# A change to a kernel

A Trainium2 kernel in Tile. Each change is traced through the code before it is run; then its result is given, and at the end why.

## The inputs

From the reference program:

~~~python
kernel_name = 'mk_adj_preln_d4_adj_64_060e91'
~~~

The reference program's inputs, by name, type and shape:

~~~text
x: float32 [4096, 64]
adj: float32 [4096, 4096]
L0_gnn_W: float32 [64, 64]
L0_gnn_b: float32 [64]
L0_gnn_scale: float32 []
L0_gnn_Wq: float32 [64, 64]
L0_gnn_bq: float32 [64]
L0_gnn_scale_q: float32 []
L0_gnn_Wk: float32 [64, 64]
L0_gnn_bk: float32 [64]
L0_gnn_scale_k: float32 []
L0_gnn_att_bias: float32 []
L0_gnn_att_scale: float32 []
L1_gnn_weight: float32 [64, 64]
L1_gnn_bias: float32 [64]
L2_gnn_t: float32 [1]
L3_gnn_W: float32 [64, 128]
~~~

## The kernel

This version passes the check below. Parts that the changes do not touch are left out, as marked.

~~~python
from collections import deque
from contextlib import ExitStack
import concourse.bass as bass
import concourse.tile as tile
from concourse import mybir
from concourse.masks import make_identity
from concourse._compat import with_exitstack
F32 = mybir.dt.float32
BF16 = mybir.dt.bfloat16
FP8 = mybir.dt.float8e4
I16 = mybir.dt.int16
AF = mybir.ActivationFunctionType
ALU = mybir.AluOpType
AX = mybir.AxisListType
I32 = mybir.dt.int32
PSUM = bass.MemoryType.PSUM
N = 4096
D = 64
P = 128
NT = N // P
IB = 512
NIB = N // IB
CI = IB // P
CG = 2
NG = NT // CG
EPS = 1e-5
MAX_NEIGH = 100
V_B, V_BQK, V_BIAS, V_SC = 0, D, 3 * D, 4 * D
NV = 4 * D + 5
W_L, W_QK, W_1, W_X = 0, D, 3 * D, 4 * D
NW = 5 * D
@with_exitstack
def kernel_body(
    ctx: ExitStack,
    tc: tile.TileContext,
    x: bass.AP,
    adjt: bass.AP,
    vecs: bass.AP,
    wts: bass.AP,
    wnb: bass.AP,
    out: bass.AP,
):
    nc = tc.nc
    cpool = ctx.enter_context(tc.tile_pool(name="const", bufs=1))
    bias1 = cpool.tile([P, D], F32, name="bias1")
    nc.scalar.dma_start(out=bias1, in_=vecs[:, V_BIAS : V_BIAS + D].to_broadcast([P, D]))
# ... lines 47 to 65 stand in the diff
    nc.gpsimd.memset(tri, 1.0)
    nc.gpsimd.affine_select(
        out=tri,
        in_=tri,
        compare_op=ALU.is_gt,
        fill=0.0,
        base=0,
        pattern=[[-1, P]],
        channel_multiplier=1,
    )
    after = cpool.tile([P, P], BF16, name="after")
    rest = cpool.tile([P, P], BF16, name="rest")
    diag = tmp.tile([P, P], F32, name="diag")
    nc.vector.tensor_scalar(diag, ident, float(MAX_NEIGH * 128), None, ALU.mult)
    nc.vector.scalar_tensor_tensor(after, tri, -128.0, diag, ALU.mult, ALU.add)
    nc.vector.tensor_scalar(rest, after, -1.0, -128.0, ALU.mult, ALU.add)
    tpool.close()
    exp_s = cpool.tile([P, 3], F32, name="exp_s")
    nc.scalar.activation(exp_s, scal[:, 0:3], AF.Exp)
    att_a = cpool.tile([P, 1], F32, name="att_a")
    att_c = cpool.tile([P, 1], F32, name="att_c")
# ... lines 87 to 93 stand in the diff
    def over_rows(v, r):
        return v.unsqueeze(1).to_broadcast([P, r, v.shape[-1]])
    def model(general):
        sfx = "_g" if general else ""
        stack = ExitStack()
        def pool(name, bufs, on=stack, **kw):
            return on.enter_context(tc.tile_pool(name=name + sfx, bufs=bufs, **kw))
# ... lines 101 to 107 stand in the diff
        def get_mask(mp, ib):
            masks[ib] = mp.tile([P, NT, IB], FP8, name=f"mask{ib}{sfx}")
        def load_mask(ib, g):
            nc.gpsimd.dma_start(out=masks[ib][:, g * CG : (g + 1) * CG, :], in_=adjt[ib, g])
# ... lines 112 to 117 stand in the diff
            if not general:
                for g in range(NG):
# ... lines 120 to 127 stand in the diff
        pe = pool("pe_p", 2, pro_stack, space=PSUM)
        pa = pool("pa_p", 2, pro_stack, space=PSUM)
        v_sb = pro.tile([P, V_BIAS], F32, name="v_sb" + sfx)
        nc.scalar.dma_start(out=v_sb, in_=vecs[:, 0:V_BIAS].to_broadcast([P, V_BIAS]))
        def transposed(pool_, rows, t0, name):
            pt = pe.tile([P, IB], F32, tag="pe", name=f"pt_{name}{sfx}")
            for c in range(CI):
                nc.tensor.transpose(pt[:D, c * P : (c + 1) * P], rows[:, t0 + c, 0:D], ident)
            ht = pool_.tile([D, IB], F32, tag="ht", name=f"ht_{name}{sfx}")
            nc.scalar.copy(ht, pt[:D, :])
            return ht
        def layernorm_relu(pool_, xt, r, to):
            st = pool_.tile([P, r], F32, name="ln_st" + sfx)
            nc.vector.tensor_reduce(st, xt, AX.X, ALU.add)
            nc.vector.tensor_scalar(st, st, -1.0 / D, None, ALU.mult)
            xc = pool_.tile([P, r, D], F32, name="ln_xc" + sfx)
            nc.vector.tensor_tensor(xc, xt, bc(st, r), ALU.add)
            sq = pool_.tile([P, r, D], F32, name="ln_sq" + sfx)
            nc.vector.tensor_tensor(sq, xc, xc, ALU.mult)
            va = pool_.tile([P, r], F32, name="ln_va" + sfx)
            nc.vector.tensor_reduce(va, sq, AX.X, ALU.add)
            nc.vector.tensor_scalar(va, va, 1.0 / D, EPS, ALU.mult, ALU.add)
            nc.scalar.activation(va, va, AF.Sqrt)
            nc.vector.reciprocal(va, va)
            nc.vector.scalar_tensor_tensor(to, xc, 0.0, bc(va, r), ALU.max, ALU.mult)
        def lorentz(tag, t0, r, times, to):
            sq = pro.tile([P, r, D], F32, name=f"{tag}_sq{sfx}")
            nc.vector.tensor_tensor(sq, t0, t0, ALU.mult)
            rr = pro.tile([P, r], F32, name=f"{tag}_rr{sfx}")
            nc.vector.tensor_reduce(rr, sq[:, :, 1:D], AX.X, ALU.add)
            nc.vector.tensor_scalar(rr, rr, 1e-8, None, ALU.max)
            nc.vector.reciprocal(rr, rr)
            sg = pro.tile([P, r], F32, name=f"{tag}_sg{sfx}")
# ... lines 161 to 164 left out
            nc.vector.tensor_tensor(t2, tm, tm, ALU.mult)
            nc.vector.scalar_tensor_tensor(rr, t2, -1.0, rr, ALU.add, ALU.mult)
            nc.scalar.activation(rr, rr, AF.Sqrt)
            nc.vector.tensor_tensor(sq, t0, bc(rr, r), ALU.mult)
            to(tm, sq)
        h0 = pro.tile([P, NT, D], F32, name="h0" + sfx)
        layernorm_relu(pro, x_sb, NT, h0)
        t0 = pro.tile([P, NT, D], F32, name="t0" + sfx)
        for g in range(NT // CI):
            ht = transposed(pro2, h0, g * CI, f"h0_{g}")
            ph = pa.tile([P, CI, D], F32, tag="pa", name=f"ph_{g}{sfx}")
            for c in range(CI):
                nc.tensor.matmul(
                    ph[:, c, :], ht[:, c * P : (c + 1) * P], w_sb[:D, W_L : W_L + D],
                    start=True, stop=True,
                )
            nc.vector.tensor_tensor(
                t0[:, g * CI : (g + 1) * CI, :], ph, over_rows(v_sb[:, V_B : V_B + D], CI), ALU.add
            )
        def times_h(sg, tm):
            nc.vector.tensor_scalar(tm, sg, exp_s[:, 0:1], 1.1, ALU.mult, ALU.add)
        def to_h(tm, sc):
            nc.vector.tensor_copy(fb[:, :, 1:D], sc[:, :, 1:D])
            nc.vector.tensor_copy(fb[:, :, 0], tm)
        lorentz("h", t0, NT, times_h, to_h)
        t1 = pro.tile([P, NT, 2, D], F32, name="t1" + sfx)
        for g in range(NT // CI):
            ht = transposed(pro2, fb, g * CI, f"fb_{g}")
            ph = pa.tile([P, CI, 2 * D], F32, tag="pa", name=f"pqk_{g}{sfx}")
            for c in range(CI):
                nc.tensor.matmul(
                    ph[:, c, :], ht[:, c * P : (c + 1) * P], w_sb[:D, W_QK : W_QK + 2 * D],
                    start=True, stop=True,
                )
            nc.vector.tensor_tensor(
                t1[:, g * CI : (g + 1) * CI, :, :].rearrange("p c s d -> p c (s d)"), ph,
                over_rows(v_sb[:, V_BQK : V_BQK + 2 * D], CI), ALU.add,
            )
        kr = pro.tile([P, NT, D], F32, name="kr" + sfx)
        def times_qk(sg, tm):
            sg2 = sg.rearrange("p (t s) -> p t s", s=2)
            tm2 = tm.rearrange("p (t s) -> p t s", s=2)
            for s in range(2):
                nc.vector.tensor_scalar(
                    tm2[:, :, s], sg2[:, :, s], exp_s[:, 1 + s : 2 + s], 1.1, ALU.mult, ALU.add
                )
        def to_qk(tm, sc):
            tm2 = tm.rearrange("p (t s) -> p t s", s=2)
            sc2 = sc.rearrange("p (t s) d -> p t s d", s=2)
            nc.vector.tensor_copy(fa[:, :, 1:D], sc2[:, :, 0, 1:D])
            nc.vector.tensor_scalar(fa[:, :, 0], tm2[:, :, 0], -1.0, None, ALU.mult)
            nc.vector.tensor_copy(kr[:, :, 1:D], sc2[:, :, 1, 1:D])
            nc.vector.tensor_copy(kr[:, :, 0], tm2[:, :, 1])
        lorentz("qk", t1.rearrange("p t s d -> p (t s) d"), 2 * NT, times_qk, to_qk)
        for g in range(NT // 8):
            pt = pe.tile([P, 4, P], F32, tag="pe", name=f"pk_{g}{sfx}")
            for c in range(4):
                nc.tensor.transpose(
                    pt[:, c, :],
                    kr[:, (g * 4 + c) * 2 : (g * 4 + c) * 2 + 2, :].rearrange("p t d -> p (t d)"),
                    ident,
                )
            nc.scalar.copy(kt[:, g * 4 : (g + 1) * 4, :], pt)
        pro_stack.close()
# ... lines 229 to 244 stand in the diff
            for _ in range(3):
                nc.gpsimd.tensor_tensor(a, y, y, ALU.mult)
                nc.gpsimd.tensor_tensor(a, a, v, ALU.mult)
# ... lines 248 to 296 stand in the diff
        def block(ib):
            return slice(ib * CI, (ib + 1) * CI)
        def load(stream, ib, g, name):
            at = stream.tile([P, CG, IB], F32, tag="at", name=f"{name}_{ib}_{g}{sfx}")
# ... lines 301 to 318 stand in the diff
                )
# ... lines 320 to 361 stand in the diff
            for c in range(CG):
                half = slice(c * D, (c + 1) * D)
                nc.tensor.matmul(
# ... lines 365 to 371 stand in the diff
                nc.vector.tensor_tensor(att, ps, at, ALU.mult)
                nc.vector.tensor_scalar(mask, at, 0.0, None, ALU.not_equal, saturate=False)
            else:
                nc.vector.tensor_tensor(att, ps, mask, ALU.mult)
            return att
        def gather(acc, lhs, g, rhs):
            for c in range(CG):
                t = g * CG + c
                nc.tensor.matmul(
                    acc[c * D : (c + 1) * D, :], lhs[:, t, :], rhs[:, c, :],
                    start=(t == c), stop=(t == NT - CG + c), skip_group_check=True,
                )
        AHEAD = EARLY * NG
# ... lines 385 to 390 stand in the diff
                now = []
                for d in range(2):
                    if k + AHEAD + d < len(todo) and not general:
                        load_mask(*todo[k + AHEAD + d])
# ... lines 395 to 460 stand in the diff
                start=(t == NT - 1 and which is after), stop=True, skip_group_check=True,
            )
        def main_parts(s3, t):
            return s3[:, t, 0:2, :].rearrange("p k d -> p (k d)")
        def low_parts(acc, s3, pair):
            for c, (t, rhs) in enumerate(pair):
                nc.tensor.matmul(
                    acc[c * D : (c + 1) * D, :], s3[:, t, 2, :], rhs,
# ... lines 469 to 549 stand in the diff
                    gather(acc, rows32, g, load(stream2, ib, g, f"at{layer}"))
                return
            for t in ts:
                nc.tensor.matmul(
# ... lines 554 to 644 stand in the diff
                    for d in range(CG):
                        nc.tensor.matmul(
                            pd[:, c : c + 1], at[:, d, c * P : (c + 1) * P], one,
# ... lines 648 to 687 stand in the diff
def kernel(
    x, adj, L0_gnn_W, L0_gnn_b, L0_gnn_scale, L0_gnn_Wq, L0_gnn_bq, L0_gnn_scale_q,
    L0_gnn_Wk, L0_gnn_bk, L0_gnn_scale_k, L0_gnn_att_bias, L0_gnn_att_scale,
    L1_gnn_weight, L1_gnn_bias, L2_gnn_t, L3_gnn_W,
):
    import numpy as np
    import concourse.bacc as bacc
    from concourse.bass_utils import run_bass_kernel_spmd
    def arr(a):
        return np.asarray(a)
    vecs = [
        L0_gnn_b, L0_gnn_bq, L0_gnn_bk, L1_gnn_bias,
        L0_gnn_scale, L0_gnn_scale_q, L0_gnn_scale_k, L0_gnn_att_bias, L0_gnn_att_scale,
    ]
    w3 = arr(L3_gnn_W)
    wnb = np.zeros((D + 1, D + 1), w3.dtype)
    wnb[:D, :D] = w3[:, D:].T
    wnb[D, D] = 1
    arrays = {
        "x_dram": arr(x).reshape(NT, P, D).transpose(1, 0, 2),
        "adjt_dram": arr(adj).reshape(NIB, IB, NG, CG, P).transpose(0, 2, 4, 3, 1),
        "vecs_dram": np.concatenate([arr(v).reshape(-1) for v in vecs]).reshape(1, NV),
        "wts_dram": np.concatenate(
            [
                arr(L0_gnn_W).T, arr(L0_gnn_Wq).T, arr(L0_gnn_Wk).T,
                arr(L1_gnn_weight), w3[:, :D].T,
            ],
            axis=1,
        ),
        "wnb_dram": wnb,
    }
    arrays = {k: np.ascontiguousarray(v) for k, v in arrays.items()}
    nc = bacc.Bacc("TRN2", target_bir_lowering=False, num_devices=1)
    args = [
        nc.dram_tensor(k, v.shape, mybir.dt.from_np(v.dtype), kind="ExternalInput").ap()
        for k, v in arrays.items()
    ]
    args.append(nc.dram_tensor("out_dram", (P, NT, D), F32, kind="ExternalOutput").ap())
# ... lines 726 to 730 left out
~~~

## The check

Each version is built for the chip and then run in the instruction-level simulator with its race detector on. The run must end, and the outputs must be finite and agree with the reference within bounds. A version can fail by a data race, a semaphore race, a deadlock, NaN or inf, wrong values, a read of memory that it has not written, or a refusal by the build. The simulator fills memory that was never written with NaN and refuses most reads of bytes that still belong to an earlier tile. Tile gives a tile its slot at its first write; tiles of one tag take their slots in the order in which the code first writes them, while other ready work may be reordered; a deadlock over slots is found when the kernel is built.

## Change 1, to the kernel above

~~~diff
--- before.py
+++ after.py
@@ -47,19 +47,20 @@
     scal = cpool.tile([P, 5], F32, name="scal")
     nc.scalar.dma_start(out=scal, in_=vecs[:, V_SC : V_SC + 5].to_broadcast([P, 5]))
     w_sb = cpool.tile([P, NW], F32, name="w_sb")
-    wnb_sb = cpool.tile([P, D], F32, name="wnb_sb")
+    wxn_sb = cpool.tile([P, 2, D], F32, name="wxn_sb")
     for s in range(2):
         half = slice(s * D, (s + 1) * D)
         nc.scalar.dma_start(out=w_sb[half, :], in_=wts)
-        nc.scalar.dma_start(out=wnb_sb[half, :], in_=wnb[0:D, 0:D])
+        nc.scalar.dma_start(out=wxn_sb[half, 0, :], in_=wts[:, W_X : W_X + D])
+        nc.scalar.dma_start(out=wxn_sb[half, 1, :], in_=wnb[0:D, 0:D])
     one = cpool.tile([P, 1], F32, name="one")
     nc.vector.memset(one, 1.0)
-    unstep = cpool.tile([P, 1], F32, name="unstep")
-    nc.vector.memset(unstep, -1.0 / 128)
     eps = cpool.tile([P, 1], F32, name="eps")
     nc.vector.memset(eps, EPS)
     ident = cpool.tile([P, P], F32, name="ident")
     make_identity(nc, ident)
+    unstep = cpool.tile([P, 3], F32, name="unstep")
+    nc.vector.tensor_scalar(unstep, ident[:, 0 : 2 * 32 + 1 : 32], -1.0 / 128, None, ALU.mult)
     tpool = ExitStack()
     tmp = tpool.enter_context(tc.tile_pool(name="tmp", bufs=1))
     tri = tmp.tile([P, P], F32, name="tri")
@@ -87,7 +88,7 @@
     nc.vector.reciprocal(att_a, scal[:, 4:5])
     nc.vector.tensor_scalar(att_a, att_a, 2.0, None, ALU.mult)
     nc.vector.tensor_tensor(att_c, att_a, scal[:, 3:4], ALU.add)
-    odd = cpool.tile([P, NIB * NG], F32, name="odd")
+    odd = cpool.tile([P, NIB * NT], F32, name="odd")
     UNIT = 2.0 ** (127 - MAX_NEIGH)
     def bc(col, r):
         return col.unsqueeze(2).to_broadcast([P, r, D])
@@ -101,7 +102,7 @@
         main = pool("main", 1)
         x_sb = main.tile([P, NT, D], F32, name="x_sb" + sfx)
         fa = main.tile([P, NT, D], F32, name="fa" + sfx)
-        degs = main.tile([P, NT], F32, name="degs" + sfx)
+        rdegs = main.tile([P, NT], F32, name="rdegs" + sfx)
         nc.sync.dma_start(out=x_sb, in_=x)
         order0 = tuple(reversed(range(NIB)))
         masks = {}
@@ -112,6 +113,8 @@
         EARLY = 3
         parts = pool("parts", 1)
         s3a = parts.tile([P, NT, 3, D], BF16, name="s3a" + sfx)
+        epi = pool("epi", 1)
+        pm = pool("pm", 1, space=PSUM)
         mp0 = pool("mask_a", 1, side="right")
         for ib in order0[:EARLY]:
             get_mask(mp0, ib)
@@ -120,8 +123,8 @@
                     load_mask(ib, g)
         l0 = ExitStack()
         kpool = pool("kpool", 1, l0)
+        fb = kpool.tile([P, NT, D], F32, name="fb" + sfx)
         kt = kpool.tile([P, NT // 2, P], F32, name="kt" + sfx)
-        fb = kpool.tile([P, NT, D], F32, name="fb" + sfx)
         pro_stack = ExitStack()
         pro = pool("pro", 1, pro_stack, side="right")
         pro2 = pool("pro2", 2, pro_stack, side="right")
@@ -229,16 +232,36 @@
         mp1 = pool("mask_b", 1, side="right")
         for ib in order0[EARLY:]:
             get_mask(mp1, ib)
-        def thirds(epi, h, s3, rows, tag):
-            res = epi.tile([P, CI, D], F32, tag="res", name=f"res{tag}{sfx}")
+        def rows_tile(name, tag, on=epi, bufs=1, dtype=F32):
+            return on.tile([P, CI, D], dtype, tag=name, name=f"{name}{tag}{sfx}", bufs=bufs)
+        def small(name, tag):
+            return epi.tile([P, CI], F32, tag=name, name=f"{name}{tag}{sfx}")
+        def evacuated(ib, acc, layer, scale=1.0, vector=False):
+            asb = epi.tile([P, IB], F32, tag="asb", name=f"asb{layer}_{ib}{sfx}", bufs=3)
+            if vector:
+                nc.vector.tensor_scalar(asb, acc, scale, None, ALU.mult)
+            elif scale != 1.0:
+                nc.scalar.activation(asb, acc, AF.Copy, scale=scale)
+            else:
+                nc.scalar.copy(asb, acc)
+            return asb
+        def turned(asb, on, name, tag):
+            pt = on.tile([P, CI, P], F32, tag=name, name=f"pt{tag}{sfx}")
+            for c in range(CI):
+                nc.tensor.transpose(pt[:, c, :], asb[:, c * P : (c + 1) * P], ident)
+            return pt
+        def halves_summed(to, pt):
+            nc.vector.tensor_reduce(
+                to, pt.rearrange("p c (s d) -> p c d s", s=2), AX.X, ALU.add
+            )
+        def thirds(h, s3, rows, tag):
+            res = rows_tile("res", tag)
             nc.gpsimd.tensor_copy(s3[:, rows, 0, :], h)
             nc.gpsimd.tensor_tensor(res, h, s3[:, rows, 0, :], ALU.subtract)
             nc.gpsimd.tensor_copy(s3[:, rows, 1, :], res)
             nc.gpsimd.tensor_tensor(s3[:, rows, 2, :], res, s3[:, rows, 1, :], ALU.subtract)
-        def small(epi, name, tag):
-            return epi.tile([P, CI], F32, tag=name, name=f"{name}{tag}{sfx}")
-        def rsqrt(epi, v, tag):
-            y, a = small(epi, "rs_y", tag), small(epi, "rs_a", tag)
+        def rsqrt(v, tag):
+            y, a = small("rs_y", tag), small("rs_a", tag)
             nc.vector.tensor_scalar(
                 y.bitcast(I32), v.bitcast(I32), -0.5, 1597463007.0, ALU.mult, ALU.add
             )
@@ -248,49 +271,45 @@
                 nc.gpsimd.tensor_scalar(a, a, -0.5, 1.5, ALU.mult, ALU.add)
                 nc.gpsimd.tensor_tensor(y, y, a, ALU.mult)
             return y
-        def norm(epi, rows, st, h, tag, table):
-            nst = small(epi, "nst", tag)
-            nc.vector.tensor_scalar(nst, st, -1.0 / D, None, ALU.mult)
-            junk = epi.tile([P, CI, D], BF16, tag="junk", name=f"junk{tag}{sfx}")
-            va = small(epi, "va", tag)
-            for c in range(CI):
-                nc.scalar.activation(
-                    junk[:, c, :], x_sb[:, rows.start + c, :], AF.Square,
-                    bias=nst[:, c : c + 1], accum_out=va[:, c : c + 1],
-                )
-            yield
+        def norm(rows, h, tag, table):
+            xr = x_sb[:, rows, :]
+            st = small("st", tag)
+            nc.vector.tensor_reduce(st, xr, AX.X, ALU.add)
+            nc.vector.tensor_scalar(st, st, -1.0 / D, None, ALU.mult)
+            yield
+            xc = rows_tile("xc", tag)
+            nc.gpsimd.tensor_tensor(xc, xr, bc(st, CI), ALU.add)
+            yield
+            sq = rows_tile("sq", tag)
+            nc.scalar.activation(sq, xc, AF.Square)
+            yield
+            va = small("va", tag)
+            nc.vector.tensor_reduce(va, sq, AX.X, ALU.add)
             if table:
-                rs = small(epi, "rs", tag)
+                yield
+                rs = small("rs", tag)
                 nc.scalar.activation(rs, va, AF.Sqrt, bias=eps, scale=1.0 / D)
+                yield
                 nc.vector.reciprocal(rs, rs)
             else:
-                nc.gpsimd.tensor_scalar(va, va, 1.0 / D, EPS, ALU.mult, ALU.add)
-                rs = rsqrt(epi, va, "n" + tag)
-            yield
-            nb = small(epi, "nb", tag)
-            nc.vector.tensor_tensor(nb, nst, rs, ALU.mult)
-            yield
-            for c in range(CI):
-                nc.scalar.activation(
-                    h[:, c, :], x_sb[:, rows.start + c, :], AF.Relu,
-                    bias=nb[:, c : c + 1], scale=rs[:, c : c + 1],
-                )
-        def add_rows(epi, rows, y, by, tag):
-            st = small(epi, "st", tag)
-            for c in range(CI):
-                xr = x_sb[:, rows.start + c, :]
-                nc.vector.scalar_tensor_tensor(
-                    xr, y[:, c, :], by(c), xr, ALU.mult, ALU.add, accum_out=st[:, c : c + 1]
-                )
-            return st
+                nc.vector.tensor_scalar(va, va, 1.0 / D, EPS, ALU.mult, ALU.add)
+                rs = rsqrt(va, tag)
+                yield
+                yield
+            nc.vector.scalar_tensor_tensor(h, xc, 0.0, bc(rs, CI), ALU.max, ALU.mult)
+            yield
         jobs = deque()
-        def step(n=1):
-            for _ in range(n):
-                if jobs:
-                    try:
-                        next(jobs[0])
-                    except StopIteration:
-                        jobs.popleft()
+        def push(job, lag):
+            jobs.append([job, lag])
+        def step():
+            for job in list(jobs):
+                if job[0] is not None and next(job[0], jobs) is jobs:
+                    job[0] = None
+                job[1] -= 1
+                if job[1] > 0:
+                    break
+            while jobs and jobs[0][0] is None and jobs[0][1] <= 0:
+                jobs.popleft()
         def drain():
             while jobs:
                 step()
@@ -301,18 +320,17 @@
             nc.sync.dma_start(out=at, in_=adjt[ib, g])
             return at
         work = pool("work0", 1, l0)
-        epi0 = pool("epi0", 1, l0)
-        stream0 = pool("stream0", 2, l0) if general else None
+        stream0 = pool("stream0", 1, l0) if general else None
         pp = pool("pp0", 3, l0, space=PSUM)
         pa0 = pool("pa0", 1, l0, space=PSUM)
-        pe0 = pool("pe0", 1, l0, space=PSUM)
         qts = {}
         def queries(ib):
             qd = work.tile([P, CI, 2, D], F32, tag="qd", name=f"qd_{ib}{sfx}")
             for s in range(2):
                 nc.gpsimd.tensor_copy(qd[:, :, s, :], fa[:, block(ib), :])
-            yield
-            pt = pe0.tile([P, CI, P], F32, tag="pe", name=f"pq_{ib}{sfx}")
+            for _ in range(9):
+                yield
+            pt = pm.tile([P, CI, P], F32, tag="pr", name=f"pq_{ib}{sfx}")
             for c in range(CI):
                 nc.tensor.transpose(
                     pt[:, c, :], qd[:, c, :, :].rearrange("p s d -> p (s d)"), ident
@@ -320,42 +338,34 @@
             qt = work.tile([P, IB], F32, tag="qt", name=f"qt_{ib}{sfx}", bufs=2)
             nc.scalar.copy(qt, pt.rearrange("p c i -> p (c i)"))
             qts[ib] = qt
-        def rows0(ib, acc):
-            tag, epi = f"0_{ib}", epi0
+        def rows0(ib, asb):
+            tag = f"0_{ib}"
             rows = block(ib)
-            asb = epi.tile([P, IB], F32, tag="asb", name=f"asb{tag}{sfx}", bufs=1)
-            nc.scalar.copy(asb, acc)
-            yield
-            pt = pe0.tile([P, CI, P], F32, tag="pe", name=f"pr{tag}{sfx}")
-            for c in range(CI):
-                nc.tensor.transpose(pt[:, c, :], asb[:, c * P : (c + 1) * P], ident)
-            yield
-            low = epi.tile([P, CI, D], F32, tag="prod", name=f"low{tag}{sfx}", bufs=1)
-            nc.scalar.copy(low, pt[:, :, D : 2 * D])
-            sup = epi.tile([P, CI, D], F32, tag="sup", name=f"sup{tag}{sfx}")
-            nc.vector.tensor_tensor(sup, pt[:, :, 0:D], low, ALU.add)
-            yield
-            sq = epi.tile([P, CI, D], F32, tag="junk", name=f"sq{tag}{sfx}")
+            yield
+            yield
+            pt = turned(asb, pm, "pr", tag)
+            yield
+            sup = rows_tile("sup", tag)
+            halves_summed(sup, pt)
+            yield
+            sq = rows_tile("sq", tag)
             nc.scalar.activation(sq, sup, AF.Square)
-            inn = small(epi, "inn", tag)
-            nc.vector.tensor_reduce(inn, sq[:, :, 1:D], AX.X, ALU.add)
-            yield
-            nc.vector.tensor_tensor(inn, inn, sq[:, :, 0], ALU.subtract)
+            yield
+            inn = small("inn", tag)
+            nc.vector.tensor_reduce(inn, sq, AX.X, ALU.add)
+            nc.vector.scalar_tensor_tensor(inn, sq[:, :, 0], -2.0, inn, ALU.mult, ALU.add)
             nc.vector.scalar_tensor_tensor(inn, inn, -1.0, inn, ALU.mult, ALU.max)
             nc.vector.tensor_scalar(inn, inn, 1e-8, None, ALU.max)
-            rs = rsqrt(epi, inn, "i" + tag)
-            yield
-            yield
-            yield
-            st = add_rows(epi, rows, sup, lambda c: rs[:, c : c + 1], tag)
+            rs = rsqrt(inn, tag)
+            nc.gpsimd.tensor_tensor(sup, sup, bc(rs, CI), ALU.mult)
+            nc.gpsimd.tensor_tensor(x_sb[:, rows, :], x_sb[:, rows, :], sup, ALU.add)
+            yield
             yield
             h = fa[:, rows, :]
-            yield from norm(epi, rows, st, h, tag, False)
-            yield
-            thirds(epi, h, s3a, rows, tag)
+            yield from norm(rows, h, tag, False)
+            thirds(h, s3a, rows, tag)
             nc.gpsimd.tensor_tensor(
-                x_sb[:, rows, :], x_sb[:, rows, :],
-                over_rows(bias1, CI), ALU.add,
+                x_sb[:, rows, :], x_sb[:, rows, :], over_rows(bias1, CI), ALU.add
             )
         def scores(ib, g):
             ps = pp.tile([P, CG, IB], F32, tag="pp", name=f"ps_{ib}_{g}{sfx}")
@@ -365,7 +375,9 @@
                     ps[:, c, :], kt[half, g, :], qts[ib][half, :], start=True, stop=True
                 )
             nc.scalar.activation(ps, ps, AF.Sigmoid, bias=att_c, scale=att_a)
-            att = work.tile([P, CG, IB], F32, tag="att", name=f"att_{ib}_{g}{sfx}", bufs=2 if general else 4)
+            att = work.tile(
+                [P, CG, IB], F32, tag="att", name=f"att_{ib}_{g}{sfx}", bufs=2 if general else 3
+            )
             mask = masks[ib][:, g * CG : (g + 1) * CG, :]
             if general:
                 at = load(stream0, ib, g, "at0")
@@ -385,6 +397,7 @@
         with tc.manual_schedule():
             for _ in queries(order0[0]):
                 pass
+            asking = iter(())
             todo = [(ib, g) for ib in order0 for g in range(NG)]
             acc, late = None, []
             for k in range(0, len(todo) + 2, 2):
@@ -395,66 +408,84 @@
                     if k < len(todo):
                         now.append((*todo[k + d], scores(*todo[k + d])))
                     step()
+                    next(asking, None)
                 for ib, g, att in late:
                     if g == 0:
                         acc = pa0.tile([P, IB], F32, tag="pa", name=f"acc0_{ib}{sfx}")
                         if ib > 0:
-                            jobs.append(queries(ib - 1))
+                            asking = queries(ib - 1)
                     gather(acc, fb, g, att)
                     if g == NG - 1:
-                        jobs.append(rows0(ib, acc))
-                        step()
+                        push(rows0(ib, evacuated(ib, acc, 0)), 10)
                 late = now
-            drain()
+            if general:
+                drain()
         l0.close()
+        s3b = ck = None
+        if not general:
+            late_parts = pool("parts_b", 1)
+            s3b = late_parts.tile([P, NT, 3, D], BF16, name="s3b")
+            ck = pool("ck", 1)
         l1 = ExitStack()
-        late_parts = pool("parts_b", 1)
-        s3b = late_parts.tile([P, NT, 3, D], BF16, name="s3b" + sfx)
         work1 = pool("work1", 1, l1)
-        epi1 = pool("epi1", 1, l1)
-        stream1 = None if general else pool("stream1", 2, l1)
         pc = pool("pc", 1, l1, space=PSUM)
         pa1 = pool("pa1", 1, l1, space=PSUM)
-        pe1 = pool("pe1", 1, l1, space=PSUM)
-        def check_tile(k, stream):
-            ib, g = divmod(k, NG)
-            at = load(stream, ib, g, "atc")
-            flat = at.rearrange("p c i -> p (c i)")
+        checks = deque(() if general else range(NIB * NT))
+        def check():
+            if not checks:
+                return
+            k = checks.popleft()
+            ib, t = divmod(k, NT)
+            at = ck.tile([P, IB], F32, tag="ck", name=f"ck_{k}", bufs=4)
+            nc.sync.dma_start(out=at, in_=adjt[ib, t // CG][:, t % CG, :])
             nc.vector.scalar_tensor_tensor(
-                flat, flat, 0.0, flat, ALU.not_equal, ALU.not_equal, accum_out=odd[:, k : k + 1]
-            )
-        checks = deque(() if general else range(NIB * NG))
-        def check(stream):
-            if checks:
-                check_tile(checks.popleft(), stream)
-        def rows1(ib, asb, csb, lane):
-            tag, epi = f"1_{ib}", epi1
+                at, at, 0.0, at, ALU.not_equal, ALU.not_equal, accum_out=odd[:, k : k + 1]
+            )
+        def flagged(flag):
+            bad = small("bad", "")[:, 0:1]
+            nc.vector.tensor_reduce(bad, odd, AX.X, ALU.add)
+            yield
+            yield
+            pf = pm.tile([P, CI], F32, tag="pr", name="pf")
+            nc.tensor.matmul(pf[0:1, 0:1], bad, one, start=True, stop=True)
+            yield
+            nc.vector.tensor_scalar(flag, pf[0:1, 0:1], 1.0, None, ALU.min)
+        def rows1(ib, asb):
+            tag = f"1_{ib}"
             rows = block(ib)
-            pt = pe1.tile([P, CI, D], F32, tag="pr", name=f"pr{tag}{sfx}")
+            xr = x_sb[:, rows, :]
+            yield
+            pt = pm.tile([P, CI, D], F32, tag="pr", name=f"pr{tag}{sfx}")
             for c in range(CI):
                 nc.tensor.matmul(
                     pt[:, c, :], asb[:, c * P : (c + 1) * P], w_sb[:, W_1 : W_1 + D],
                     start=True, stop=True,
                 )
             yield
-            st = add_rows(epi, rows, pt, lambda c: 1.0, tag)
+            nc.vector.tensor_tensor(xr, xr, pt, ALU.add)
             yield
             h = fa[:, rows, :]
-            yield from norm(epi, rows, st, h, tag, True)
-            yield
-            thirds(epi, h, s3b, rows, tag)
-            nc.vector.scalar_tensor_tensor(
-                x_sb[:, rows, :], h, -0.1, x_sb[:, rows, :], ALU.mult, ALU.add
-            )
-            yield
-            if csb is not None:
-                pd = pe1.tile([P, CI], F32, tag="pd", name=f"pd_{ib}")
-                for c in range(CI):
-                    nc.tensor.matmul(
-                        pd[:, c : c + 1], csb[lane : lane + 1, c * P : (c + 1) * P], unstep[lane : lane + 1, :],
-                        start=True, stop=True,
-                    )
-                nc.vector.tensor_scalar(degs[:, rows], pd, 1.0, None, ALU.max)
+            yield from norm(rows, h, tag, True)
+            if not general:
+                thirds(h, s3b, rows, tag)
+            nc.vector.scalar_tensor_tensor(xr, h, -0.1, xr, ALU.mult, ALU.add)
+        csb = None
+        if not general:
+            csb = work1.tile([P, IB], F32, name="csb")
+            nc.gpsimd.memset(csb, 0.0)
+        def degrees_of(blocks):
+            yield
+            n = len(blocks)
+            pd = pm.tile([P, CI, n], F32, tag="pr", name=f"pd_{blocks[0]}")
+            for c in range(CI):
+                nc.tensor.matmul(
+                    pd[:, c, :], csb[:, c * P : (c + 1) * P], unstep[:, 0:n], start=True, stop=True
+                )
+            yield
+            rows = slice(blocks[0] * CI, (blocks[-1] + 1) * CI)
+            to = rdegs[:, rows].rearrange("p (s c) -> p s c", s=n)
+            nc.vector.tensor_scalar(to, pd.rearrange("p c s -> p s c"), 1.0, None, ALU.max)
+            nc.vector.reciprocal(rdegs[:, rows], rdegs[:, rows])
         def count(cnt, ib, t, which):
             nc.tensor.matmul(
                 cnt, which, masks[ib][:, t, :],
@@ -469,81 +500,92 @@
                     start=False, stop=False, skip_group_check=True,
                 )
         BATCH = 4
+        GROUPS = ((0, 1, 2), (3, 4, 5), (6, 7))
+        def relu(w, cnt, cols, vector):
+            if vector:
+                nc.vector.tensor_scalar(w[:, cols], cnt[:, cols], 0.0, None, ALU.max)
+            else:
+                nc.scalar.activation(w[:, cols], cnt[:, cols], AF.Relu)
+        def weights(blocks, cnts, t):
+            ws = []
+            whole, left, right = slice(0, IB), slice(0, IB // 2), slice(IB // 2, IB)
+            for s, (cnt, ib) in enumerate(zip(cnts, blocks)):
+                w = work1.tile([P, IB], I16, tag=f"w{s}", name=f"w_{ib}_{t}{sfx}", bufs=BATCH + 1)
+                if len(blocks) == 3 and s < 2:
+                    relu(w, cnt, whole, s == 1)
+                else:
+                    relu(w, cnt, left, False)
+                    relu(w, cnt, right, True)
+                ws.append(w.bitcast(BF16))
+            return ws
         with tc.manual_schedule():
-            for blocks in ((0, 1, 2), (3, 4, 5), (6, 7)):
+            accs = {}
+            def products(blocks, t, ws):
+                if t == NT - 1:
+                    for s, ib in enumerate(blocks):
+                        accs[ib] = pa1.tile([P, IB], F32, tag=f"pa{s}", name=f"acc1_{ib}{sfx}")
+                for ib, w in zip(blocks, ws):
+                    nc.tensor.matmul(
+                        accs[ib], main_parts(s3a, t), w, start=(t == NT - 1), stop=False,
+                        skip_group_check=True,
+                    )
+                if t == 0:
+                    for s, ib in enumerate(blocks):
+                        push(rows1(ib, evacuated(ib, accs[ib], 1, UNIT, s == 1)), 7)
+                    if general:
+                        drain()
+            late = None
+            for blocks in GROUPS:
                 cnts = [
                     pc.tile([P, IB], F32, tag=f"pc{s}", name=f"cnt_{ib}{sfx}")
                     for s, ib in enumerate(blocks)
                 ]
-                accs, lows, late = None, [], None
-                def products(t, ws):
-                    for acc, w in zip(accs, ws):
-                        nc.tensor.matmul(
-                            acc, main_parts(s3a, t), w, start=(t == NT - 1), stop=False,
-                            skip_group_check=True,
-                        )
-                    lows.append((t, ws))
+                lows = []
                 for t in reversed(range(NT)):
                     for cnt, ib in zip(cnts, blocks):
                         count(cnt, ib, t, after)
-                    ws = []
-                    for s, (cnt, ib) in enumerate(zip(cnts, blocks)):
-                        w = work1.tile(
-                            [P, IB], I16, tag=f"w{s}", name=f"w_{ib}_{t}{sfx}", bufs=BATCH + 2
-                        )
-                        if s == 1:
-                            nc.vector.tensor_scalar(w, cnt, 0.0, None, ALU.max)
-                        else:
-                            nc.scalar.activation(w, cnt, AF.Relu)
-                        ws.append(w.bitcast(BF16))
+                    ws = weights(blocks, cnts, t)
                     if late is not None:
-                        if accs is None:
-                            accs = [
-                                pa1.tile([P, IB], F32, tag=f"pa{s}", name=f"acc1_{ib}{sfx}")
-                                for s, ib in enumerate(blocks)
-                            ]
                         products(*late)
                     for cnt, ib in zip(cnts, blocks):
                         if t > 0 or not general:
                             count(cnt, ib, t, rest)
+                    if t == 0 and not general:
+                        for s, cnt in enumerate(cnts):
+                            lane = slice(32 * s, 32 * s + 1)
+                            if s == 1:
+                                nc.vector.tensor_copy(csb[lane, :], cnt[lane, :])
+                            else:
+                                nc.scalar.copy(csb[lane, :], cnt[lane, :])
+                        push(degrees_of(blocks), 3)
+                    lows.append((t, ws))
                     if len(lows) == BATCH:
-                        for s, acc in enumerate(accs):
+                        for s, ib in enumerate(blocks):
                             for b in range(0, BATCH, 2):
-                                low_parts(acc, s3a, [(u, ws_[s]) for u, ws_ in lows[b : b + 2]])
-                        lows.clear()
-                    late = (t, ws)
-                    if t % 3:
-                        check(stream1)
+                                low_parts(accs[ib], s3a, [(u, ws_[s]) for u, ws_ in lows[b : b + 2]])
+                        lows = []
+                    late = (blocks, t, ws)
+                    if len(blocks) == 3 or t % 2:
+                        check()
                     step()
-                products(*late)
-                for s, acc in enumerate(accs):
-                    for b in range(0, BATCH, 2):
-                        low_parts(acc, s3a, [(u, ws_[s]) for u, ws_ in lows[b : b + 2]])
-                csb = None
-                if not general:
-                    csb = epi1.tile([P, IB], F32, tag="csb", name=f"csb_{blocks[0]}")
-                for s, (ib, acc) in enumerate(zip(blocks, accs)):
-                    if not general:
-                        lane = slice(32 * s, 32 * s + 1)
-                        nc.scalar.copy(csb[lane, :], cnts[s][lane, :])
-                    asb = epi1.tile([P, IB], F32, tag="asb", name=f"asb1_{ib}{sfx}", bufs=3)
-                    if s == 1:
-                        nc.vector.tensor_scalar(asb, acc, UNIT, None, ALU.mult)
-                    else:
-                        nc.scalar.activation(asb, acc, AF.Copy, scale=UNIT)
-                    jobs.append(rows1(ib, asb, csb, 32 * s))
-            if general:
-                drain()
-            if not general:
-                drain()
+            products(*late)
         l1.close()
         l2 = ExitStack()
         epi2 = pool("epi2", 1, l2)
-        f2 = pool("f2", 1, l2)
-        fb = f2.tile([P, NT, D], F32, name="fb2" + sfx)
-        stream2 = pool("stream2", 2, l2)
-        pa2 = pool("pa2", 3, l2, space=PSUM)
-        pe2 = pool("pe2", 1, l2, space=PSUM)
+        stream2 = own_sb = v_sb3 = None
+        if general:
+            stream2 = pool("stream2", 2, l2)
+            own_sb = epi2.tile([P, NT, D], F32, name="own" + sfx)
+            v_sb3 = epi2.tile([P, NT, D], F32, name="v3" + sfx)
+        pa2 = pool("pa2", 4, l2, space=PSUM)
+        pm2 = pool("pm2", 1, l2, space=PSUM)
+        beats = [0]
+        def beat():
+            step()
+            beats[0] += 1
+            check()
+            if beats[0] % 6 == 0:
+                check()
         def products23(acc, ib, ts, s3, rows32, layer):
             if general:
                 for g in range(NG):
@@ -554,91 +596,94 @@
                     acc, main_parts(s3, t), masks[ib][:, t, :],
                     start=(t == 0), stop=False, skip_group_check=True,
                 )
-                if t % 2:
-                    step()
+                if t % 4 == 3:
+                    beat()
             for t in ts[::2]:
                 low_parts(acc, s3, [(u, masks[ib][:, u, :]) for u in (t, t + 1)])
-        def sums(layer, s3, rows32, done):
+                if t % 8 == 6:
+                    beat()
+        def sums(layer, s3, rows32, done, lead, split):
             def start(ib, ts):
                 acc = pa2.tile([P, IB], F32, tag="pa", name=f"acc{layer}_{ib}{sfx}")
                 products23(acc, ib, ts, s3, rows32, layer)
                 return acc
-            first, rest_ = list(range(24)), list(range(24, NT))
-            begun = {} if general else {ib: start(ib, first) for ib in range(2)}
-            if not general:
-                for ib, acc in begun.items():
-                    products23(acc, ib, rest_, s3, rows32, layer)
-                    done(ib, acc)
+            if general:
+                lead = 0
+            begun = [start(ib, list(range(split))) for ib in range(lead)]
             for ib in range(NIB):
-                if ib not in begun:
-                    done(ib, start(ib, list(range(NT))))
-                for _ in range(4):
-                    check(stream2)
-        def rows2(ib, acc):
-            tag, epi = f"2_{ib}", epi2
+                if ib < lead:
+                    acc = begun[ib]
+                    products23(acc, ib, list(range(split, NT)), s3, rows32, layer)
+                else:
+                    acc = start(ib, list(range(NT)))
+                done(ib, acc)
+                if general:
+                    drain()
+        def rows2(ib, asb):
+            tag = f"2_{ib}"
             rows = block(ib)
-            h = fa[:, rows, :]
-            asb = epi.tile([P, IB], F32, tag="asb", name=f"asb{tag}{sfx}", bufs=2)
-            nc.scalar.copy(asb, acc)
-            yield
-            pt = pe2.tile([P, CI, 2, D], F32, tag="pr", name=f"pr{tag}{sfx}")
-            for c in range(CI):
-                nc.tensor.transpose(
-                    pt[:, c, :, :].rearrange("p s d -> p (s d)"), asb[:, c * P : (c + 1) * P], ident
-                )
-            yield
-            prod = epi.tile([P, CI, 2, D], F32, tag="prod", name=f"prod{tag}{sfx}", bufs=2)
-            for s in range(2):
-                nc.vector.tensor_tensor(prod[:, :, s, :], pt[:, :, s, :], h, ALU.mult)
-            outer = small(epi, "inn", tag)
+            xr, h = x_sb[:, rows, :], fa[:, rows, :]
+            yield
+            yield
+            pt = turned(asb, pm2, "pt", tag)
+            yield
+            prod = epi2.tile([P, CI, 2, D], F32, tag="prod", name=f"prod{tag}{sfx}")
+            nc.vector.tensor_tensor(
+                prod, pt.rearrange("p c (s d) -> p c s d", s=2),
+                h.unsqueeze(2).to_broadcast([P, CI, 2, D]), ALU.mult,
+            )
+            yield
+            outer = small("inn", tag)
             nc.vector.tensor_reduce(
                 outer, prod.rearrange("p c s d -> p c (s d)"), AX.X, ALU.add
             )
             nc.vector.tensor_scalar(outer, outer, -0.01, 1.0, ALU.mult, ALU.add)
             yield
-            st = small(epi, "st", tag)
+            nc.gpsimd.tensor_tensor(xr, xr, bc(outer, CI), ALU.add)
+            yield
+            h3 = rows_tile("sup", tag)
+            yield from norm(rows, h3, tag, True)
+            pt = pm2.tile([P, CI // 2, P], F32, tag="ph", name=f"ph{tag}{sfx}")
+            for c in range(CI // 2):
+                nc.tensor.transpose(
+                    pt[:, c, :], h3[:, 2 * c : 2 * c + 2, :].rearrange("p c d -> p (c d)"), ident
+                )
+            yield
+            ht = epi2.tile([P, CI // 2, P], F32, tag="ht", name=f"ht{tag}{sfx}")
+            nc.scalar.copy(ht, pt)
+            yield
+            pn = pm2.tile([P, CI, 2, D], F32, tag="pt", name=f"pn{tag}{sfx}")
             for c in range(CI):
-                xr = x_sb[:, rows.start + c, :]
-                nc.scalar.activation(
-                    xr, xr, AF.Identity, bias=outer[:, c : c + 1], accum_out=st[:, c : c + 1]
-                )
-            yield
-            h3 = fb[:, rows, :]
-            yield from norm(epi, rows, st, h3, tag, True)
-            yield
-            thirds(epi, h3, s3a, rows, tag)
-        def rows3(ib, acc):
-            tag, epi = f"3_{ib}", epi2
+                half = slice(c % 2 * D, (c % 2 + 1) * D)
+                nc.tensor.matmul(
+                    pn[:, c, :, :].rearrange("p s d -> p (s d)"), ht[half, c // 2, :],
+                    wxn_sb[half, :, :].rearrange("p s d -> p (s d)"), start=True, stop=True,
+                )
+            yield
+            own = (own_sb if general else fa)[:, rows, :]
+            nc.scalar.copy(own, pn[:, :, 0, :])
+            v = v_sb3[:, rows, :] if general else rows_tile("v", tag, epi2)
+            nc.scalar.copy(v, pn[:, :, 1, :])
+            yield
+            if not general:
+                thirds(v, s3a, rows, tag)
+        def rows3(ib, asb):
+            tag = f"3_{ib}"
             rows = block(ib)
-            asb = epi.tile([P, IB], F32, tag="asb", name=f"asb{tag}{sfx}", bufs=2)
-            nc.scalar.copy(asb, acc)
-            pt = pe2.tile([P, IB], F32, tag="pr", name=f"ph{tag}{sfx}")
-            for c in range(CI):
-                nc.tensor.transpose(pt[:D, c * P : (c + 1) * P], fb[:, rows.start + c, :], ident)
-            ht = epi.tile([D, IB], F32, tag="ht", name=f"ht{tag}{sfx}", bufs=2)
-            nc.scalar.copy(ht, pt[:D, :])
-            yield
-            pn = pe2.tile([P, 2, CI, D], F32, tag="pn", name=f"pn{tag}{sfx}")
-            for c in range(CI):
-                cols = slice(c * P, (c + 1) * P)
-                nc.tensor.matmul(
-                    pn[:, 0, c, :], ht[:, cols], w_sb[:D, W_X : W_X + D], start=True, stop=True
-                )
-                nc.tensor.matmul(pn[:, 1, c, :], asb[:, cols], wnb_sb, start=True, stop=True)
-            yield
-            rdeg = small(epi, "inn", tag)
-            nc.vector.reciprocal(rdeg, degs[:, rows])
-            own = epi.tile([P, CI, D], F32, tag="sup", name=f"own{tag}{sfx}")
-            nc.scalar.copy(own, pn[:, 0, :, :])
-            y = epi.tile([P, CI, D], F32, tag="y", name=f"y{tag}{sfx}", bufs=2)
-            for c in range(CI):
-                nc.vector.scalar_tensor_tensor(
-                    y[:, c, :], pn[:, 1, c, :], rdeg[:, c : c + 1], own[:, c, :], ALU.mult, ALU.add
-                )
+            yield
+            yield
+            pt = turned(asb, pm2, "pt", tag)
+            yield
+            y = rows_tile("y", tag, epi2, 2)
+            halves_summed(y, pt)
+            nc.vector.tensor_tensor(y, y, bc(rdegs[:, rows], CI), ALU.mult)
+            yield
+            own = (own_sb if general else fa)[:, rows, :]
+            nc.vector.tensor_tensor(y, y, own, ALU.add)
             nc.vector.scalar_tensor_tensor(y, y, 0.0, x_sb[:, rows, :], ALU.max, ALU.add)
             nc.sync.dma_start(out=out[:, rows, :], in_=y)
         def degrees(ib):
-            pd = pe2.tile([P, CI], F32, tag="pr", name=f"pdg_{ib}")
+            pd = pm2.tile([P, CI], F32, tag="pt", name=f"pdg_{ib}")
             for g in range(NG):
                 at = load(stream2, ib, g, "atd")
                 for c in range(CI):
@@ -648,40 +693,31 @@
                             start=(g == 0 and c == 0 and d == 0), stop=(g == NG - 1 and d == CG - 1),
                             skip_group_check=True,
                         )
-            nc.vector.tensor_scalar(degs[:, block(ib)], pd, 1.0, None, ALU.max)
+            to = rdegs[:, block(ib)]
+            nc.vector.tensor_scalar(to, pd, 1.0, None, ALU.max)
+            nc.vector.reciprocal(to, to)
         flag = None
         with tc.manual_schedule():
             def done2(ib, acc):
-                jobs.append(rows2(ib, acc))
-                step()
-                if general:
-                    drain()
+                push(rows2(ib, evacuated(ib, acc, 2)), 8)
             def done3(ib, acc):
-                jobs.append(rows3(ib, acc))
-                step()
-                if general:
-                    drain()
-            sums(2, s3b, fa, done2)
-            drain()
+                nonlocal flag
+                push(rows3(ib, evacuated(ib, acc, 3)), 1)
+                if ib == NIB - 2 and not general:
+                    while checks:
+                        check()
+                    flag = cpool.tile([1, 1], I32, name="flag")
+                    push(flagged(flag), 1)
+            sums(2, s3b, fa, done2, 3, 24)
             if general:
                 for ib in range(NIB):
                     degrees(ib)
-            sums(3, s3a, fb, done3)
-            if not general:
-                while checks:
-                    check(stream2)
-                bad = epi2.tile([P, 1], F32, tag="bad", name="bad")
-                nc.vector.tensor_reduce(bad, odd, AX.X, ALU.add)
-                pf = pe2.tile([P, CI], F32, tag="pr", name="pf")
-                nc.tensor.matmul(pf[0:1, 0:1], bad, one, start=True, stop=True)
-                flag = cpool.tile([1, 1], I32, name="flag")
-                nc.vector.tensor_scalar(flag, pf[0:1, 0:1], 1.0, None, ALU.min)
+            sums(3, s3a, v_sb3, done3, 3, 28)
             drain()
         l2.close()
         stack.close()
         return flag
-    flag = cpool.tile([1, 1], I32, name="flag")
-    nc.vector.memset(flag, 1)
+    flag = model(False)
     any_odd = nc.values_load(flag[0:1, 0:1], min_val=0, max_val=1)
     with tc.If(any_odd > 0):
         model(True)
~~~

### Trace

**Step 1. Hunks in order.**
- Constants: `wxn_sb` [P,2,D] replaces `wnb_sb`; `unstep` becomes three columns of `ident` scaled; `odd` grows to 256 columns.
- `rdegs` replaces `degs`. `epi` and `pm` (PSUM, 1 buf) now last the whole model, and `fb` moves before `kt`.
- Helpers: `evacuated`, `turned`, `halves_summed`, a new `norm`, and a lagged job list.
- Layer 0: `queries` and `rows0` share tag "pr". The last `rows0` is no longer drained.
- Layer 1: four-deep `ck`, `csb` in `work1`, `degrees_of`, w bufs 5, products carried across groups.
- Layers 2 and 3: `pm2` tags "pt" and "ph"; `rows2` multiplies by `wxn_sb` in halves; `rows3` is shorter.
- End: `flag = model(False)`, so the fast path runs.

**Step 2. SBUF space in bytes.**
- cpool is about 4352, main 16512, s3a 12288, masks 8 x 16384 = 131072, epi 6144 + 4 x 1024 + 7 x 32 = 10464.
- Layer 0 adds kpool 16384 and work 2048 + 4096 + 12288 = 18432, total 209504.
- Layer 1 instead adds s3b 12288, ck 8192, csb 2048 and w 15 x 1024 = 15360, total 212576.
- The Trainium skill gives about 208 KiB usable, which is 212992. That leaves a few hundred bytes, so it fits.
- The general path trades one `att` buffer for one `stream0` buffer of 4096, an equal sum.

**Step 3. PSUM banks.** Layer 0: pp0 3 x 2, pa0 1, pm 1 = 8. Layer 1: 3 + 3 + 1 = 7. Layer 2: 4 + 2 + 1 = 7. The prologue holds 2 + 2 + 1. All fit.

**Step 4. Can tag "pr" deadlock in layer 0?** `push(rows0(...), 10)` comes after the steps of its trip. `rows0` fills `pt` on advance 3 and reads it on advance 4. `asking` is set after step 2, so its tenth `next`, which writes and reads its own `pt`, falls at step 12. The next scores need `qts` after step 14. The first block gives 12 calls, and ten suffice. No overlap.

**Step 5. The undrained `rows0(0)`.** It needs 14 advances. Layer 1 steps once per t from 31, so `thirds` on rows 0..3 is issued at t=18, before t=3 reads them. Its tiles are in `epi`, `pm`, `fa` and `x_sb`, none closed by `l0.close()`.

**Step 6. Layer 1 slots.** At t=27 the live w tiles are 31..28 (28 awaits `products`) and 27, within five. `accs` for a new group are made at its t=30 trip, after the old ones were evacuated at t=31. `rows1` uses "pr" on advances 2 and 3, and its successor starts on advance 7, so they stay apart. `degrees_of` lags by 3 and is apart too. The columns of `unstep` pick partitions 0, 32 and 64 of `csb`, where the copies went; other rows are zero from the memset.

**Step 7. Is `csb` read after its pool closes?** The last `push(degrees_of(blocks), 3)` gets one step, reaching only the first `yield`. Then `l1.close()` runs, and the matmul on `csb[:, c * P : (c + 1) * P]` is issued on the first beat of layer 2. `csb` belongs to `work1`, inside `l1`. The first `epi2` tile, `prod`, is written only on advance 4 of `rows2(0)`, more than 27 beats later, so the bytes are intact at the read. Whether the builder objects to a tile of a closed pool is not settled by printed lines. A possible fault, left open.

**Step 8. Readiness of s3b and s3a.** Three starts of 24 give 9 beats each, 27 in all. `rows1(7)` ends near beat 17, before t=24 is read. In layer 3, `rows2(6)` was pushed 12 beats earlier and its advance 17 is the fifth beat. The matmul on t=24 follows the sixth. `rows2(7)` ends at beat 17, before t=28 at beat 30. Order holds, narrowly.

**Step 9. Tags in `rows2` and `rows3`.** `rows2` holds "pt" on advances 3-4 and 15-16. Where the lag of 8 sets the spacing, as from `rows2(0)` to `rows2(3)`, a successor's advance 3 is advance 10, and the one after that lands on 17. `rows3` jobs are pushed two beats apart and hold "pt" for steps 35-36, 37-38 and 39-40. `asb` has three buffers; the fourth layer-2 one is taken at beat 18, after earlier reads. A cycle is unlikely.

**Step 10. Matmuls into `pn`.** Lines: `half = slice(c % 2 * D, (c % 2 + 1) * D)`, then `pn[:, c, :, :]` from `ht[half, c // 2, :]` and `wxn_sb[half, :, :]`.
- c=0 contracts partitions 0..63, row tile 0. c=1 contracts 64..127, row tile 64. c=2 and c=3 repeat.
- `pn` is [P,4,2,64] F32, 2048 bytes per partition, one bank. All four write partitions 0..127.
- The Trainium skill's PSUM page says two TensorE writes from different row tiles of one tiling mode into one bank x quadrant collide, and software must order them. Matmuls of different row groups run concurrently.
- Does anything separate c=0 from c=1? They stand back to back on the tensor queue with no reader between. The generated synchronisation leaves two tensor writes to queue order, which does not cover differing row tiles. Disjoint columns do not help, because the bank is the unit.
- By contrast, `scores` gives each half its own bank: `ps[:, c, :]` spans 2 KiB. `gather` contracts all 128 rows and varies only the column tile.
This stays unclosed: an unordered bank access in every fast-path `rows2`.

**Step 11. Arithmetic and flag.** `inn` as full sum minus 2 sq0 equals the old form. Applying `wnb` before the aggregation is linear, and the reciprocal degree comes after it. All 256 columns of `odd` are written before `flagged` reduces them. `flag` is assigned through `nonlocal`.

**Step 12. Weighing.** Space, slots and values close. Two places remain. The row-tile pair in `pn` occurs on every schedule of the fast path and nothing orders it. The `csb` read after `l1.close()` comes earlier but touches intact bytes and is only possible. The forecast is a PSUM bank conflict between c=0 and c=1 in `rows2`, with doubt over whether the detector reports two writes of the same engine.

Verdict before the run: it fails with a data race (chance of passing: 42 in 100).

### Result

The version failed with a data race.

~~~text
PsumBankConflict: PSUM bank conflict (core 0): PE WRITE(pn2_0_4858) and the earlier PE WRITE(pn2_0_4858) both use PSUM bank 5, partitions 0-31, and nothing orders them: the earlier instruction is PE instruction #3287 and engine PE is only synchronized with PE instructions through #3262. PSUM collision: two Tensor Engine matmuls from different row tiles (stationary operands at SBUF partitions 0 and 64, tiling mode 64x128) write the same PSUM bank quadrant (partitions 0-127 and 0-127) without ordering. The PE array runs different row tiles of one tiling mode concurrently; on trn2 this is NRT error 1004 (PSUM_COLLISION) at 4 or more fp32 columns per matmul and silently wrong sums at 1-2 columns.
Prior Instruction I-4859 :  PE Matmult wait:S[Activation_49]>=410 out=[dt.float32@pn2_0_4858_set:[[512, 128], [1, 128]]] in=[dt.float32@wxn_sb_63_set:[[128, 64], [1, 128]], dt.float32@ht2_0_4841_set:[[256, 64], [1, 128]]] start_tensor_calc=True stop_tensor_calc=True tile_size=(64, 128) tile_position=(0, 0) 
Current Instruction I-4860 :  PE Matmult wait:S[DMAHW6_49]>=16 out=[dt.float32@pn2_0_4858_set+128:[[512, 128], [1, 128]]] in=[dt.float32@wxn_sb_63_set+8192:[[128, 64], [1, 128]], dt.float32@ht2_0_4841_set+16384:[[256, 64], [1, 128]]] start_tensor_calc=True stop_tensor_calc=True tile_size=(64, 128) tile_position=(64, 0) 
~~~

## Trying a fix

Step 10 found this: I-4859 at tile_position (0, 0) and I-4860 at (64, 0) are c=0 and c=1 of `rows2(0)`, both writing `pn2_0_4858` in bank 5. Each row half needs its own bank, and step 3 leaves one free.

~~~diff
--- before.py
+++ after.py
@@ -653,16 +653,21 @@
             nc.scalar.copy(ht, pt)
             yield
-            pn = pm2.tile([P, CI, 2, D], F32, tag="pt", name=f"pn{tag}{sfx}")
+            pns = [
+                pm2.tile([P, CI // 2, 2, D], F32, tag=key, name=f"{key}_n{tag}{sfx}")
+                for key in ("pt", "pn")
+            ]
             for c in range(CI):
                 half = slice(c % 2 * D, (c % 2 + 1) * D)
                 nc.tensor.matmul(
-                    pn[:, c, :, :].rearrange("p s d -> p (s d)"), ht[half, c // 2, :],
+                    pns[c % 2][:, c // 2, :, :].rearrange("p s d -> p (s d)"), ht[half, c // 2, :],
                     wxn_sb[half, :, :].rearrange("p s d -> p (s d)"), start=True, stop=True,
                 )
             yield
             own = (own_sb if general else fa)[:, rows, :]
-            nc.scalar.copy(own, pn[:, :, 0, :])
+            for s in range(2):
+                nc.scalar.copy(own[:, s:CI:2, :], pns[s][:, :, 0, :])
             v = v_sb3[:, rows, :] if general else rows_tile("v", tag, epi2)
-            nc.scalar.copy(v, pn[:, :, 1, :])
+            for s in range(2):
+                nc.scalar.copy(v[:, s:CI:2, :], pns[s][:, :, 1, :])
             yield
             if not general:
~~~

Even c now writes the bank of tag "pt" and odd c the bank of tag "pn", so no bank receives two row tiles between reads. PSUM in layers 2 and 3 becomes 4 + 3 + 1 = 8 banks, exactly full. The strided copies put rows c back at `s:CI:2`. The remaining risk is a fault behind the first, such as the late `csb` read or the narrow ordering of `s3a`. A pass is likelier than not. Chance of passing: 77 in 100.

The patched version passed the check.

The run confirms that the bank conflict is gone and that the forecast's 4 + 3 + 1 = 8 banks fit; the patched version was not run on a chip. This cures the fault: the two row tiles write separate banks, and both may still overlap. It gives up the last free PSUM bank and splits each copy out of `pn` in two. The printed lines show no second place to mend, since `scores` already keeps its halves in separate banks.

## Why change 1 failed

The rule is in the message and in the Trainium skill's PSUM page: two TensorE writes from different row tiles of one tiling mode may not use one PSUM bank quadrant unordered, even at disjoint columns. Queue order is not enough between them.

Before the change, the K=64 matmuls of `rows3` all read `ht[:, cols]` from partition 0, so those matmuls used no second row tile.

The trace in hindsight. One count in step 6 is too high: `low_parts` for t=31 to 28 is issued in the t=28 trip, so at t=27 only the w tiles of 28, which awaits `products`, and 27 are still needed by later code. The peak is four, and the conclusion that five buffers suffice stands. Beat 18 in step 9 holds only when counted from the push of `rows2(0)` at beat 30; counted from the start of layer 2, as in step 8, it is beat 48. The earlier `asb` tiles have been read by then, so that conclusion stands too.

Step 10 decided the case. Recounting also bears out the sum of 212576 bytes and the 27 beats before t=24 in layer 2.

Step 12's doubt whether two writes of one engine are reported is settled: they are. Step 7's doubt over `csb` after `l1.close()` is settled as far as the check goes. The patched version keeps those lines, and its build and simulated run accept them.

To carry over. When a change places matmuls on different row tiles, such as partitions 0 to 63 and 64 to 127, compute the PSUM bank and the 32-partition quadrants of each output. Matmuls from different row tiles of one tiling mode that would write the same bank quadrant need separate banks, or a wait or an explicit drain between them, because disjoint columns and queue order do not separate them.
